# A change to a kernel

A Trainium2 kernel in Tile for eight cores. Each change is traced through the code before it is run; then its result is given, and at the end why.

## The inputs

From the reference program:

~~~python
kernel_name = 'mk_audio_tower_d1_tok_audfeat512_r4_2c1d9d'
~~~

The reference program's inputs, by name, type and shape, before any split over the cores:

~~~text
x: bfloat16 [8, 32, 750]
L0_tok_W_ve: bfloat16 [128, 32]
L0_tok_b_ve: bfloat16 [128]
L0_tok_W_lin: bfloat16 [128, 128]
L0_tok_b_lin: bfloat16 [128]
L0_attn_gamma: bfloat16 [128]
L0_attn_w_qkv: bfloat16 [128, 1536]
L0_attn_temperature: bfloat16 [8, 1, 1]
L0_attn_w_out: bfloat16 [512, 128]
L0_ffn_Wr: bfloat16 [128, 8]
L0_ffn_br: bfloat16 [8]
L0_ffn_W1: bfloat16 [8, 128, 512]
L0_ffn_b1: bfloat16 [8, 512]
L0_ffn_W2: bfloat16 [8, 512, 128]
L0_ffn_b2: bfloat16 [8, 128]
~~~

## The kernel

This version passes the check below. Lines that stand in the diff are not repeated here, as marked.

~~~python
import math
import concourse.bass as bass
import concourse.tile as tile
from concourse import mybir
from concourse.libnrt import (
    PhysicalAddress,
    get_dma_mask_from_physical,
    logical_to_physical_core_id,
)
BF = mybir.dt.bfloat16
F32 = mybir.dt.float32
ACT = mybir.ActivationFunctionType
OP = mybir.AluOpType
AX = mybir.AxisListType
T = 750
J = 6
PV = 125
D = 128
# ... lines 19 to 26 stand in the diff
    root = logical_to_physical_core_id(base, node, trn_type="TRN2")
    mine = arm.pa.phys
    mask = get_dma_mask_from_physical(mine, root)
    pa = PhysicalAddress.from_phys(root, node_id=node)
    total = 0
    for r in range(8):
        ph = logical_to_physical_core_id(base + r, node, trn_type="TRN2")
        total += bin(get_dma_mask_from_physical(ph, root)).count("1")
    return pa, mask, total
def kernel(tc: tile.TileContext, ins: dict, outs: list) -> None:
    nc = tc.nc
    x = ins["x"]
    w_ve, b_ve = ins["L0_tok_W_ve"], ins["L0_tok_b_ve"]
    w_lin, b_lin = ins["L0_tok_W_lin"], ins["L0_tok_b_lin"]
    gamma, w_qkv = ins["L0_attn_gamma"], ins["L0_attn_w_qkv"]
    temp, w_out = ins["L0_attn_temperature"], ins["L0_attn_w_out"]
    w_r, b_r = ins["L0_ffn_Wr"], ins["L0_ffn_br"]
    w1, b1, w2, b2 = ins["L0_ffn_W1"], ins["L0_ffn_b1"], ins["L0_ffn_W2"], ins["L0_ffn_b2"]
    out = outs[0][:, :, :]
    b_ve, b_lin, gamma, b_r = b_ve[:], b_lin[:], gamma[:], b_r[:]
# ... lines 47 to 226 stand in the diff
        nc.vector.tensor_tensor(t1[:], t1[:], qs[:].unsqueeze(2).broadcast_to([128, 4, 64]), OP.mult)
        ea = sb.tile([128, 4, 64], F32, name="ea")
        nc.scalar.activation(ea[:], t1[:], ACT.Exp)
        sm = sb.tile([128, 4], F32, name="sm")
        nc.vector.tensor_reduce(sm[:], ea[:], AX.X, OP.add)
        rs = sb.tile([128, 4], F32, name="rs")
# ... lines 233 to 349 stand in the diff
~~~

## The check

Each version is built for the chip and then run in the instruction-level simulator with its race detector on. The run must end, and the outputs must be finite and agree with the reference within bounds. A version can fail by a data race, a semaphore race, a deadlock, NaN or inf, wrong values, a read of memory that it has not written, or a refusal by the build. The simulator fills memory that was never written with NaN and refuses most reads of bytes that still belong to an earlier tile. Tile gives a tile its slot at its first write; tiles of one tag take their slots in the order in which the code first writes them, while other ready work may be reordered; a deadlock over slots is found when the kernel is built.

## Change 1, to the kernel above

~~~diff
--- before.py
+++ after.py
@@ -19,8 +19,6 @@
 E = 8
 def input_shard_spec():
     return {"x": (("core_a", "core_b", "hbm"), None, None)}
-def bcast_rows(ap, n):
-    return ap.broadcast(0, n) if ap.shape[0] == 1 else ap
 def root_route(arm):
     node = arm.node_id_4
     base = arm.logical - arm.logical % 8
@@ -47,180 +45,195 @@
     temp, w_r, w1, b1, w2, b2, w_out = temp[:, :, :], w_r[:, :], w1[:, :, :], b1[:, :], w2[:, :, :], b2[:, :], w_out[:, :]
     with (
         tc.sbuf_pool(name="sb", bufs=1) as sb,
-        tc.sbuf_pool(name="wk", bufs=6) as wk,
+        tc.sbuf_pool(name="wk", bufs=8) as wk,
         tc.psum_pool(name="pacc", bufs=1) as pacc,
-        tc.psum_pool(name="pu", bufs=3) as pu,
+        tc.psum_pool(name="pu", bufs=6) as pu,
     ):
-        def unit(dt=F32, n=512):
-            return pu.tile([128, 2, n], dt, name="u", tag="u")
-        xs2 = sb.tile([64, T], BF, name="xs2")
-        nc.sync.dma_start(out=xs2[0:32, :], in_=x[0, :, :])
-        nc.sync.dma_start(out=xs2[32:64, :], in_=x[0, :, :])
-        wve = sb.tile([128, 65], BF, name="wve")
+        def unit(dt=F32):
+            return pu.tile([128, 512 if dt == F32 else 1024], dt, name="u", tag="u")
+        nc.scalar.preload_act_table_set("natural_log_exp_and_others")
+        xx = sb.tile([128, T], BF, name="xx")
+        S = sb.tile([128, T], BF, name="S")
         wlin = sb.tile([128, 128], BF, name="wlin")
+        wve = sb.tile([128, 128], BF, name="wve")
+        bcol = sb.tile([128, 2], BF, name="bcol")
+        wqkv = sb.tile([128, 1536], BF, name="wqkv")
+        gam = sb.tile([128, 1], BF, name="gam")
+        tmp = sb.tile([128, 4], BF, name="tmp")
+        wout = sb.tile([128, 4, 128], BF, name="wout")
+        wr = sb.tile([128, 8], BF, name="wr")
+        wr127 = sb.tile([128, 8], BF, name="wr127")
+        w1t = sb.tile([128, E, 512], BF, name="w1t")
+        w1b = sb.tile([128, E, 512], BF, name="w1b")
+        w2t = sb.tile([128, E, 4, 128], BF, name="w2t")
+        b2t = sb.tile([128, 128], BF, name="b2t")
+        nc.sync.dma_start(out=xx[96:128, :], in_=x[0, :, :])
         nc.scalar.dma_start(out=wlin[:], in_=w_lin[:, :])
+        nc.sync.dma_start(out=xx[64:96, :], in_=x[0, :, :])
         nc.scalar.dma_start(out=wve[:, 0:32], in_=w_ve[:, :])
-        nc.scalar.dma_start(out=wve[:, 32:64], in_=w_ve[:, :])
-        nc.scalar.dma_start(out=wve[:, 64:65], in_=b_ve.unsqueeze(1))
-        blin = sb.tile([1, 128], BF, name="blin")
-        nc.scalar.dma_start(out=blin[:], in_=b_lin.unsqueeze(0))
-        gam = sb.tile([128, 1], BF, name="gam")
-        nc.scalar.dma_start(out=gam[:], in_=gamma.unsqueeze(1))
-        tmp = sb.tile([128, 4], BF, name="tmp")
+        nc.sync.dma_start(out=S[0:32, :], in_=x[0, :, :])
+        nc.sync.dma_start(out=S[32:64, 1:T], in_=x[0, :, 0:T - 1])
+        nc.gpsimd.dma_start(out=bcol[:, 0:1], in_=b_ve.unsqueeze(1))
+        nc.gpsimd.dma_start(out=bcol[:, 1:2], in_=b_lin.unsqueeze(1))
+        nc.sync.dma_start(out=wqkv[:], in_=w_qkv[:, :])
+        nc.gpsimd.dma_start(out=gam[:], in_=gamma.unsqueeze(1))
+        nc.sync.dma_start(out=wout[:], in_=w_out.rearrange("(p r) n -> r p n", r=128))
         tv = temp.rearrange("(p r) a b -> r (a b p)", r=2)
-        nc.scalar.dma_start(out=tmp[0:64, :], in_=tv[0:1, :].broadcast_to([64, 4]))
-        nc.scalar.dma_start(out=tmp[64:128, :], in_=tv[1:2, :].broadcast_to([64, 4]))
-        wqkv = sb.tile([128, 1536], BF, name="wqkv")
-        nc.sync.dma_start(out=wqkv[:], in_=w_qkv[:, :])
-        wout = sb.tile([128, 4, 128], BF, name="wout")
-        nc.sync.dma_start(out=wout[:], in_=w_out.rearrange("(p r) n -> r p n", r=128))
-        wr = sb.tile([128, 8], BF, name="wr")
-        nc.sync.dma_start(out=wr[0:127, :], in_=w_r[0:127, :])
-        nc.sync.dma_start(out=wr[127:128, :], in_=b_r.unsqueeze(0))
-        wr127 = sb.tile([128, 8], BF, name="wr127")
-        nc.sync.dma_start(out=wr127[0:127, :], in_=w_r[127:128, :].broadcast_to([127, 8]))
-        w1t = sb.tile([128, E, 512], BF, name="w1t")
-        nc.sync.dma_start(out=w1t[0:127, :, :], in_=w1.rearrange("e d f -> d e f")[0:127])
-        nc.sync.dma_start(out=w1t[127:128, :, :], in_=b1.unsqueeze(0))
-        w1b = sb.tile([128, E, 512], BF, name="w1b")
-        nc.sync.dma_start(out=w1b[0:127, :, :], in_=w1.rearrange("e d f -> d e f")[127:128].broadcast_to([127, 8, 512]))
-        w2t = sb.tile([128, E, 4, 128], BF, name="w2t")
-        nc.sync.dma_start(out=w2t[:], in_=w2.rearrange("e (p c) d -> p e c d", c=4))
-        b2t = sb.tile([8, 128], BF, name="b2t")
-        nc.sync.dma_start(out=b2t[:], in_=b2[:, :])
+        nc.sync.dma_start(out=tmp[0:64, :], in_=tv[0:1, :].broadcast_to([64, 4]))
+        nc.sync.dma_start(out=tmp[64:128, :], in_=tv[1:2, :].broadcast_to([64, 4]))
+        w1v = w1.rearrange("e d f -> d e f")
+        w2v = w2.rearrange("e (p c) d -> p e c d", c=4)
+        for q in (slice(0, 4), slice(4, 8)):
+            nc.sync.dma_start(out=w1t[0:127, q, :], in_=w1v[0:127, q])
+            nc.sync.dma_start(out=w1b[0:127, q, :], in_=w1v[127:128, q].broadcast_to([127, 4, 512]))
+            if q.start == 0:
+                nc.sync.dma_start(out=w1t[127:128, :, :], in_=b1.unsqueeze(0))
+                nc.sync.dma_start(out=wr[0:127, :], in_=w_r[0:127, :])
+                nc.sync.dma_start(out=wr[127:128, :], in_=b_r.unsqueeze(0))
+                nc.sync.dma_start(out=wr127[0:127, :], in_=w_r[127:128, :].broadcast_to([127, 8]))
+            nc.sync.dma_start(out=w2t[:, q, :, :], in_=w2v[:, q])
+        for i in range(3):
+            nc.sync.dma_start(out=b2t[32 * i:32 * i + 8, :], in_=b2[:, :])
         ones = sb.tile([128, 128], BF, name="ones")
         nc.vector.memset(ones[:], 1.0)
-        ident = sb.tile([128, 128], BF, name="ident")
-        nc.gpsimd.affine_select(out=ident[:], in_=ones[:], pattern=[[-1, 128]], compare_op=OP.is_equal,
+        idc = sb.tile([128, 256], BF, name="idc")
+        ident = idc[:, 0:128]
+        nc.gpsimd.affine_select(out=ident, in_=ones[:], pattern=[[-1, 128]], compare_op=OP.is_equal,
                                 fill=0.0, base=0, channel_multiplier=1)
-        c9 = sb.tile([64, T], BF, name="c9")
-        c9f = sb.tile([64, T], F32, name="c9f")
-        nc.gpsimd.memset(c9f[:], 0.9)
-        mhalf = sb.tile([128, 8], F32, name="mhalf")
-        nc.gpsimd.memset(mhalf[:], -0.5)
-        scol = sb.tile([65, 1], F32, name="scol")
-        nc.gpsimd.memset(scol[:], 0.05)
-        nc.gpsimd.memset(scol[64:65, :], 1.0)
-        e65 = sb.tile([1, 65], BF, name="e65")
-        nc.gpsimd.memset(e65[:], 0.0)
-        nc.gpsimd.memset(e65[:, 64:65], 1.0)
-        lnb = sb.tile([128, 1], F32, name="lnb")
-        nc.gpsimd.memset(lnb[:], 10.0 * math.log(2.0))
-        sel = sb.tile([8, E, 128], BF, name="sel")
-        nc.gpsimd.memset(sel[:], 1.0)
-        nc.gpsimd.affine_select(out=sel[:], in_=sel[:], pattern=[[-1, 8], [0, 128]], compare_op=OP.is_equal,
-                                fill=0.0, base=0, channel_multiplier=1)
-        S = sb.tile([65, J * 128], BF, name="S")
-        nc.gpsimd.memset(S[0:64, T:768], 0.0)
-        nc.gpsimd.memset(S[64:65, :], 1.0)
+        nc.vector.tensor_scalar(idc[:, 128:256], ident, -1.0 / 128, None, OP.add)
+        c9 = sb.tile([128, T], F32, name="c9")
+        nc.vector.memset(c9[:], 0.9)
+        scol = sb.tile([128, 1], F32, name="scol")
+        for i, v in enumerate((0.05, -0.05, -0.005, 0.005)):
+            nc.vector.memset(scol[32 * i:32 * i + 32, :], v)
+        lnb = sb.tile([128, 3], F32, name="lnb")
+        nc.vector.memset(lnb[:, 0:1], 10.0 * math.log(2.0))
+        nc.vector.memset(lnb[:, 1:2], 20.0 * math.log(2.0))
+        nc.vector.memset(lnb[:, 2:3], 1e-5)
+        x2 = sb.tile([128, J, 128], BF, name="x2")
+        nc.gpsimd.memset(x2[:], 0.0)
+        nc.gpsimd.memset(x2[:, :, 127:128], 1.0)
+        cwp = sb.tile([128, J, 32], BF, name="cwp")
+        nc.gpsimd.memset(cwp[:], 0.0)
+        for i in range(1, 4):
+            nc.gpsimd.tensor_copy(wve[:, 32 * i:32 * i + 32], wve[:, 0:32])
+        pt = unit()
+        nc.tensor.matmul(pt[:, 0:256], lhsT=wlin[:], rhs=idc[:], start=True, stop=True)
+        wlT = sb.tile([128, 256], BF, name="wlT")
+        nc.scalar.copy(wlT[:], pt[:, 0:256])
+        pw = unit()
+        nc.tensor.matmul(pw[:, 0:256], lhsT=wve[:], rhs=wlT[:], start=True, stop=True)
+        wc = sb.tile([128, 256], BF, name="wc")
+        nc.scalar.mul(wc[:], pw[:, 0:256], scol[:])
+        pb = unit()
+        nc.tensor.matmul(pb[0:1, 0:256], lhsT=bcol[:, 0:1], rhs=wlT[:], start=True, stop=False)
+        nc.tensor.matmul(pb[0:1, 0:256], lhsT=bcol[:, 1:2], rhs=idc[:], start=False, stop=True)
+        brow = sb.tile([1, 2, 3, 128], BF, name="brow")
+        for i in range(3):
+            nc.scalar.copy(brow[:, :, i, :], pb[0:1, 0:256].rearrange("a (k n) -> a k n", k=2))
+        gamf = sb.tile([128, 1], F32, name="gamf")
+        nc.gpsimd.tensor_copy(gamf[:], gam[:])
+        z0 = sb.tile([128, 1], F32, name="z0")
+        nc.vector.tensor_scalar(z0[96:128, :], xx[96:128, T - 2:T - 1], -90.0, None, OP.mult)
+        nc.vector.scalar_tensor_tensor(z0[96:128, :], xx[96:128, T - 1:T], 100.0, z0[96:128, :], OP.mult, OP.add)
+        nc.vector.tensor_tensor_scan(S[96:128, :][:, ::-1], c9[96:128, :], xx[96:128, :][:, ::-1], z0[96:128, :],
+                                     OP.mult, OP.add)
+        y0 = sb.tile([128, 1], F32, name="y0")
+        nc.vector.tensor_scalar(y0[64:96, :], xx[64:96, 0:1], 10.0, None, OP.mult)
+        nc.vector.tensor_scalar(S[64:96, 0:1], xx[64:96, 0:1], 10.0, None, OP.mult)
+        nc.scalar.copy(S[32:64, 0:1], S[0:32, 0:1])
+        H = T // 2
+        nc.vector.tensor_tensor_scan(S[64:96, 1:H], c9[64:96, 1:H], xx[64:96, 0:H - 1], y0[64:96, :], OP.mult, OP.add)
+        nc.vector.tensor_tensor_scan(S[64:96, H:T], c9[64:96, H:T], xx[64:96, H - 1:T - 1], S[64:96, H - 1:H],
+                                     OP.mult, OP.add)
+        Sv = S[:].rearrange("k (g p j) -> k g j p", g=2, j=3)
+        acc = pacc.tile([128, 2, 512], F32, name="acc")
+        def at(t_, j):
+            return t_[j // 3][:, (j % 3) * 128:(j % 3 + 1) * 128]
+        av = [acc[:, g, :] for g in range(2)]
+        hc = [unit(), unit()]
+        for g in range(2):
+            nc.tensor.matmul(hc[g][:, 0:384], lhsT=ones[0:1, :], rhs=brow[:, 1].rearrange("a b c -> a (b c)"),
+                             start=True, stop=False, skip_group_check=True)
+        ss = sb.tile([128, J], F32, name="ss")
+        vm = sb.tile([128, J], F32, name="vm")
+        vl = sb.tile([128, J], F32, name="vl")
+        r1 = sb.tile([128, J], F32, name="r1")
+        junk = sb.tile([128, 128], BF, name="junk")
+        xn = sb.tile([128, J, 128], BF, name="xn")
+        st = sb.tile([128, J, 6], F32, name="st")
+        cps = unit()
+        k = 1e-24 / 128
+        for g in range(2):
+            js = slice(3 * g, 3 * g + 3)
+            for j in range(3 * g, 3 * g + 3):
+                nc.tensor.matmul(at(hc, j)[0:PV], lhsT=Sv[:, g, j % 3, :], rhs=wc[:, 128:256], start=False,
+                                 stop=j % 3 == 2, skip_group_check=True)
+            for j in range(3 * g, 3 * g + 3):
+                nc.scalar.activation(junk[0:PV], at(hc, j)[0:PV], ACT.Square, accum_out=ss[0:PV, j:j + 1])
+            nc.vector.tensor_scalar(vm[0:PV, js], ss[0:PV, js], 1.0 / 128, 1e-5 * k, OP.mult, OP.max)
+            nc.scalar.activation(vl[0:PV, js], vm[0:PV, js], ACT.Ln, scale=float(2.0 ** 40))
+            nc.scalar.activation(r1[0:PV, js], vl[0:PV, js], ACT.Exp, scale=-0.5, bias=lnb[0:PV, 1:2])
+            nc.vector.tensor_tensor(xn[0:PV, js, :], hc[g][0:PV, 0:384].rearrange("a (b c) -> a b c", b=3),
+                                    r1[0:PV, js].unsqueeze(2).broadcast_to([PV, 3, 128]), OP.mult)
+            for j in range(3 * g, 3 * g + 3):
+                nc.tensor.matmul(cps[:, 0:128], lhsT=xn[0:PV, j, :], rhs=xn[0:PV, j, :], start=j == 0, stop=j == J - 1)
+        cmat = sb.tile([128, 128], BF, name="cmat")
+        nc.vector.tensor_scalar(cmat[:], cps[:, 0:128], gamf[:], None, OP.mult)
+        ck_ps, cq_ps = unit(), unit()
+        nc.tensor.matmul(ck_ps[:], lhsT=cmat[:], rhs=wqkv[:, 512:1024], start=True, stop=True)
+        nc.tensor.matmul(cq_ps[:], lhsT=cmat[:], rhs=wqkv[:, 0:512], start=True, stop=True)
+        cwk = sb.tile([128, 512], BF, name="cwk")
+        nc.scalar.mul(cwk[:], ck_ps[:], gamf[:])
+        prod = sb.tile([128, 1024], BF, name="prod")
+        nc.vector.scalar_tensor_tensor(prod[:, 0:512], cq_ps[:], gamf[:], wqkv[:, 0:512], OP.mult, OP.mult)
+        for g in range(2):
+            nc.tensor.matmul(acc[:, g, 0:384], lhsT=ones[0:1, :], rhs=brow[:, 0].rearrange("a b c -> a (b c)"),
+                             start=True, stop=False, skip_group_check=True)
+        for j in range(J):
+            nc.tensor.matmul(at(av, j)[0:PV], lhsT=Sv[:, j // 3, j % 3, :], rhs=wc[:, 0:128], start=False, stop=False,
+                             skip_group_check=True)
+        wvT = sb.tile([128, 4, 128], BF, name="wvT")
+        pv = unit(BF)
+        for p in range(4):
+            nc.tensor.transpose(pv[:, p * 128:(p + 1) * 128], wqkv[:, 1024 + p * 128:1024 + (p + 1) * 128], ident)
+        nc.scalar.copy(wvT[:].rearrange("a b c -> a (b c)"), pv[:, 0:512])
+        xnT = sb.tile([128, J, 128], BF, name="xnT")
+        xps = unit(BF)
+        for j in range(J):
+            nc.tensor.transpose(xps[:, j * 128:j * 128 + PV], xn[0:PV, j, :], idc[0:PV, 0:PV])
+        xpv = xps[:, 0:768].rearrange("a (b c) -> a b c", b=J)
+        nc.vector.tensor_copy(xnT[:, :, 0:PV], xpv[:, :, 0:PV])
+        nc.gpsimd.tensor_sub(wr[0:127, :], wr[0:127, :], wr127[0:127, :])
+        for e in range(E):
+            nc.gpsimd.tensor_sub(w1t[0:127, e, :], w1t[0:127, e, :], w1b[0:127, e, :])
         land = sb.tile([128, 8, 2, 384], BF, name="land")
         nc.gpsimd.memset(land[:], 0.0)
-        pt = unit(BF, 1024)
-        nc.tensor.transpose(pt[:, 0, 0:128], wlin[:], ident[:])
-        wlinT = sb.tile([128, 128], BF, name="wlinT")
-        nc.scalar.copy(wlinT[:], pt[:, 0, 0:128])
-        pw = unit()
-        nc.tensor.matmul(pw[0:65, 0, 0:128], lhsT=wve[:], rhs=wlinT[:], start=True, stop=False)
-        nc.tensor.matmul(pw[0:65, 0, 0:128], lhsT=e65[:], rhs=blin[:], start=False, stop=True)
-        wcf = sb.tile([65, 128], F32, name="wcf")
-        wsum = sb.tile([65, 1], F32, name="wsum")
-        nc.scalar.activation(wcf[:], pw[0:65, 0, 0:128], ACT.Identity, scale=scol[:], accum_out=wsum[:])
-        wc = sb.tile([65, 128], BF, name="wc")
-        nc.vector.tensor_copy(wc[:], wcf[:])
-        wmean = sb.tile([65, 1], F32, name="wmean")
-        nc.vector.tensor_scalar(wmean[:], wsum[:], 1.0 / 128, None, OP.mult)
-        wcc = sb.tile([65, 128], BF, name="wcc")
-        nc.vector.tensor_scalar(wcc[:], wcf[:], wmean[:], None, OP.subtract)
-        gamf = sb.tile([128, 1], F32, name="gamf")
-        nc.vector.tensor_copy(gamf[:], gam[:])
-        wq = sb.tile([128, 1536], BF, name="wq")
-        nc.vector.tensor_scalar(wq[:], wqkv[:], gamf[:], None, OP.mult)
-        pv = unit(BF, 1024)
+        nc.vector.tensor_tensor(prod[:, 512:1024], wqkv[:, 512:1024], cwk[:], OP.mult)
+        nr_ps, g_ps = unit(), unit()
+        for h in range(8):
+            p, r = h // 2, h % 2
+            nc.tensor.matmul(g_ps[r * 64:(r + 1) * 64, p * 64:(p + 1) * 64], lhsT=wqkv[:, h * 64:(h + 1) * 64],
+                             rhs=cwk[:, h * 64:(h + 1) * 64], start=p == 0, stop=p == 3, skip_group_check=True)
         for p in range(4):
-            nc.tensor.transpose(pv[:, 0, p * 128:(p + 1) * 128], wq[:, 1024 + p * 128:1024 + (p + 1) * 128], ident[:])
-        wvT = sb.tile([128, 4, 128], BF, name="wvT")
-        nc.scalar.copy(wvT[:].rearrange("a b c -> a (b c)"), pv[:, 0, 0:512])
-        expt = sb.tile([128, 4], F32, name="expt")
-        nc.scalar.activation(expt[:], tmp[:], ACT.Exp)
-        nc.vector.tensor_sub(wr[0:127, :], wr[0:127, :], wr127[0:127, :])
-        for e in range(E):
-            nc.gpsimd.tensor_sub(w1t[0:127, e, :], w1t[0:127, e, :], w1b[0:127, e, :])
-        d = sb.tile([64, T], F32, name="d")
-        nc.vector.memset(d[:, 0:1], 0.0)
-        nc.vector.tensor_sub(d[:, 1:T], xs2[:, 1:T], xs2[:, 0:T - 1])
-        d10 = sb.tile([64, 1], F32, name="d10")
-        nc.vector.tensor_scalar(d10[:], d[:, T - 1:T], 10.0, None, OP.mult)
-        nc.vector.tensor_tensor_scan(S[0:32, 0:T], c9f[0:32, :], d[0:32, :], 0.0, OP.mult, OP.add)
-        nc.vector.tensor_tensor_scan(S[32:64, 0:T][:, ::-1], c9f[32:64, :], d[32:64, :][:, ::-1], d10[32:64, :],
-                                     OP.mult, OP.add)
-        Sv = S[:].rearrange("k (p j) -> k j p", j=J)
-        acc = pacc.tile([128, 2, 512], F32, name="acc")
-        def at(t_, j):
-            return t_[:, j // 3, (j % 3) * 128:(j % 3 + 1) * 128]
-        hc = unit()
-        for j in range(J):
-            nc.tensor.matmul(at(hc, j), lhsT=Sv[:, j, :], rhs=wcc[:], start=j % 3 == 0, stop=j % 3 == 2)
-        for j in range(J):
-            nc.tensor.matmul(at(acc, j), lhsT=Sv[:, j, :], rhs=wc[:], start=j % 3 == 0, stop=False,
-                             skip_group_check=True)
-        ss = sb.tile([128, J], F32, name="ss")
-        junk = sb.tile([128, 128], BF, name="junk")
-        for j in range(J):
-            nc.scalar.activation(junk[:], at(hc, j), ACT.Square, accum_out=ss[:, j:j + 1])
-        k = 1e-24 / 128
-        vt = sb.tile([128, J], F32, name="vt")
-        nc.vector.tensor_scalar(vt[:], ss[:], k / 128, 1e-5 * k, OP.mult, OP.add)
-        vm = sb.tile([128, J], F32, name="vm")
-        nc.vector.scalar_tensor_tensor(vm[:], ss[:], 1.0 / 128, vt[:], OP.mult, OP.max)
-        r1 = sb.tile([128, J], F32, name="r1")
-        nc.gpsimd.tensor_tensor(r1[:], vm[:], mhalf[:, 0:J], OP.pow)
-        xn = sb.tile([128, J, 128], BF, name="xn")
-        for j in range(J):
-            if j % 2:
-                nc.scalar.mul(xn[:, j, :], at(hc, j), r1[:, j:j + 1])
-            else:
-                nc.vector.tensor_scalar(xn[:, j, :], at(hc, j), r1[:, j:j + 1], None, OP.mult)
-        cps = unit()
-        for j in range(J):
-            nc.tensor.matmul(cps[:, 0, 0:128], lhsT=xn[0:PV, j, :], rhs=xn[0:PV, j, :], start=j == 0, stop=j == J - 1)
-        cmat = sb.tile([128, 128], BF, name="cmat")
-        nc.vector.tensor_copy(cmat[:], cps[:, 0, 0:128])
-        xps = unit(BF, 1024)
-        for j in range(J):
-            nc.tensor.transpose(xps[:, 0, j * 128:(j + 1) * 128], xn[:, j, :], ident[:])
-        xnT = sb.tile([128, J, 128], BF, name="xnT")
-        nc.vector.tensor_copy(xnT[:].rearrange("a b c -> a (b c)"), xps[:, 0, 0:768])
-        cw_ps = unit()
-        for s in range(2):
-            nc.tensor.matmul(cw_ps[:, s, :], lhsT=cmat[:], rhs=wq[:, s * 512:(s + 1) * 512], start=True, stop=True)
-        cwk = sb.tile([128, 512], BF, name="cwk")
-        nc.scalar.copy(cwk[:], cw_ps[:, 1, :])
-        prod = sb.tile([128, 1024], BF, name="prod")
-        nc.vector.tensor_tensor(prod[:, 0:512], wq[:, 0:512], cw_ps[:, 0, :], OP.mult)
-        nc.vector.tensor_tensor(prod[:, 512:1024], wq[:, 512:1024], cwk[:], OP.mult)
-        at_ps = unit()
-        nrm = at_ps[:, 0, 0:260]
-        for p in range(4):
-            nc.tensor.matmul(at_ps[:, 0, 256 + p:257 + p], lhsT=prod[:, p * 128:(p + 1) * 128], rhs=ones[:, 0:1],
+            nc.tensor.matmul(nr_ps[:, 256 + p:257 + p], lhsT=prod[:, p * 128:(p + 1) * 128], rhs=ones[:, 0:1],
                              start=p == 0, stop=False, skip_group_check=True)
         kv = prod[:, 512:1024].rearrange("q (p r e) -> q r p e", r=2, e=64)
         for r in range(2):
-            nc.tensor.matmul(at_ps[r * 64:(r + 1) * 64, 0, 0:256], lhsT=ones[:, 0:64], rhs=kv[:, r], start=False,
+            nc.tensor.matmul(nr_ps[r * 64:(r + 1) * 64, 0:256], lhsT=ones[:, 0:64], rhs=kv[:, r], start=False,
                              stop=True, skip_group_check=True)
-        for h in range(8):
-            p, r = h // 2, h % 2
-            nc.tensor.matmul(at_ps[r * 64:(r + 1) * 64, 1, p * 64:(p + 1) * 64], lhsT=wq[:, h * 64:(h + 1) * 64],
-                             rhs=cwk[:, h * 64:(h + 1) * 64], start=p == 0, stop=p == 3, skip_group_check=True)
         nm = sb.tile([128, 260], F32, name="nm")
-        nc.vector.tensor_scalar(nm[:], nrm, 1e-24, None, OP.max)
+        nc.vector.tensor_scalar(nm[:], nr_ps[:, 0:260], 1e-24, None, OP.max)
         nl = sb.tile([128, 260], F32, name="nl")
         nc.scalar.activation(nl[:], nm[:], ACT.Ln, scale=float(2.0 ** 20))
         rn = sb.tile([128, 260], F32, name="rn")
-        nc.scalar.activation(rn[:], nl[:], ACT.Exp, scale=-0.5, bias=lnb[:])
+        nc.scalar.activation(rn[:], nl[:], ACT.Exp, scale=-0.5, bias=lnb[:, 0:1])
+        expt = sb.tile([128, 4], F32, name="expt")
+        nc.scalar.activation(expt[:], tmp[:], ACT.Exp)
+        t1 = sb.tile([128, 4, 64], F32, name="t1")
+        nc.vector.tensor_tensor(t1[:].rearrange("a b c -> a (b c)"), g_ps[:, 0:256], rn[:, 0:256], OP.mult)
         qs = sb.tile([128, 4], F32, name="qs")
         nc.vector.scalar_tensor_tensor(qs[:], rn[:, 256:260], 8.0, expt[:], OP.mult, OP.mult)
-        t1 = sb.tile([128, 4, 64], F32, name="t1")
-        nc.vector.tensor_tensor(t1[:].rearrange("a b c -> a (b c)"), at_ps[:, 1, 0:256], rn[:, 0:256], OP.mult)
         mx = sb.tile([128, 4], F32, name="mx")
         nc.vector.tensor_reduce(mx[:], t1[:], AX.X, OP.max)
         nc.vector.tensor_tensor(t1[:], t1[:], mx[:].unsqueeze(2).broadcast_to([128, 4, 64]), OP.subtract)
@@ -233,117 +246,144 @@
         nc.vector.reciprocal(rs[:], sm[:])
         en = sb.tile([128, 4, 64], BF, name="en")
         nc.vector.tensor_tensor(en[:], ea[:], rs[:].unsqueeze(2).broadcast_to([128, 4, 64]), OP.mult)
-        u_ps = unit()
+        u_ps = [unit(), unit()]
         for p in range(4):
             for r in range(2):
                 q = slice(r * 64, (r + 1) * 64)
-                nc.tensor.matmul(u_ps[q, r, p * 128:(p + 1) * 128], lhsT=en[q, p, :], rhs=wout[q, p, :],
-                                 start=p == 0, stop=p == 3, skip_group_check=True)
+                nc.tensor.matmul(u_ps[p // 2][q, (p % 2) * 128:(p % 2 + 1) * 128], lhsT=en[q, p, :],
+                                 rhs=wout[q, p, :], start=p % 2 == 0, stop=p % 2 == 1, skip_group_check=True)
         um = sb.tile([128, 4, 128], BF, name="um")
-        nc.scalar.copy(um[0:64].rearrange("a b c -> a (b c)"), u_ps[0:64, 0, :])
-        nc.vector.tensor_copy(um[64:128].rearrange("a b c -> a (b c)"), u_ps[64:128, 1, :])
+        nc.scalar.copy(um[:, 0:2].rearrange("a b c -> a (b c)"), u_ps[0][:, 0:256])
+        nc.vector.tensor_copy(um[:, 2:4].rearrange("a b c -> a (b c)"), u_ps[1][:, 0:256])
         m_ps = unit()
         for p in range(4):
-            nc.tensor.matmul(m_ps[:, 0, 0:128], lhsT=wvT[:, p, :], rhs=um[:, p, :], start=p == 0, stop=p == 3)
+            nc.tensor.matmul(m_ps[:, 0:128], lhsT=wvT[:, p, :], rhs=um[:, p, :], start=p == 0, stop=p == 3)
         mm = sb.tile([128, 128], BF, name="mm")
-        nc.vector.tensor_copy(mm[:], m_ps[:, 0, 0:128])
-        for j in range(J):
-            nc.tensor.matmul(at(acc, j), lhsT=xnT[:, j, :], rhs=mm[:], start=False, stop=False, skip_group_check=True)
-        st = sb.tile([128, J, 6], F32, name="st")
+        nc.vector.tensor_scalar(mm[:], m_ps[:, 0:128], gamf[:], None, OP.mult)
         mv = sb.tile([128, J, 2], F32, name="mv")
-        for j in range(J):
-            nc.vector.bn_stats(st[:, j, :], at(acc, j))
-            nc.vector.bn_aggr(mv[:, j, :], st[:, j, :])
-        ve = sb.tile([128, J], F32, name="ve")
-        nc.vector.tensor_scalar(ve[:], mv[:, :, 1], 1e-5, None, OP.add)
+        l2v = sb.tile([128, J], F32, name="l2v")
         r2 = sb.tile([128, J], F32, name="r2")
-        nc.gpsimd.tensor_tensor(r2[:], ve[:], mhalf[:, 0:J], OP.pow)
-        x2 = sb.tile([128, J, 128], BF, name="x2")
         nb = sb.tile([128, J], F32, name="nb")
-        nc.vector.scalar_tensor_tensor(nb[:], mv[:, :, 0], -1.0, r2[:], OP.mult, OP.mult)
-        for j in range(J):
-            if j % 2:
-                nc.scalar.activation(x2[:, j, 0:127], at(acc, j)[:, 0:127], ACT.Identity, scale=r2[:, j:j + 1],
-                                     bias=nb[:, j:j + 1])
-            else:
-                nc.vector.tensor_scalar(x2[:, j, 0:127], at(acc, j)[:, 0:127], mv[:, j, 0:1], r2[:, j:j + 1],
-                                        OP.subtract, OP.mult)
-        nc.gpsimd.memset(x2[:, :, 127:128], 1.0)
-        x2ps = unit(BF, 1024)
-        for j in range(J):
-            nc.tensor.transpose(x2ps[:, 0, j * 128:(j + 1) * 128], x2[:, j, :], ident[:])
-        x2T = sb.tile([128, J * 128], BF, name="x2T")
-        nc.vector.tensor_copy(x2T[:], x2ps[:, 0, 0:768])
-        lg_ps = unit()
-        for j in range(J):
-            nc.tensor.matmul(lg_ps[:, 0, j * 8:(j + 1) * 8], lhsT=x2T[:, j * 128:(j + 1) * 128], rhs=wr[:],
-                             start=j == 0, stop=j == J - 1, skip_group_check=True)
+        x2T = sb.tile([128, J, 128], BF, name="x2T")
+        m1 = sb.tile([128, J], F32, name="m1")
+        m2 = sb.tile([128, J], F32, name="m2")
+        es = sb.tile([128, J], F32, name="es")
+        er = sb.tile([128, J], F32, name="er")
         lg = sb.tile([128, J, 8], F32, name="lg")
-        nc.vector.tensor_copy(lg[:].rearrange("a b c -> a (b c)"), lg_ps[:, 0, 0:48])
-        m1 = sb.tile([128, J], F32, name="m1")
-        nc.vector.tensor_reduce(m1[:], lg[:], AX.X, OP.max)
-        nc.vector.tensor_tensor(lg[:], lg[:], m1[:].unsqueeze(2).broadcast_to([128, J, 8]), OP.subtract)
         ex = sb.tile([128, J, 8], F32, name="ex")
-        nc.scalar.activation(ex[:], lg[:], ACT.Exp)
-        l2 = sb.tile([128, J, 8], F32, name="l2")
-        nc.vector.tensor_scalar(l2[:], lg[:], 0.0, -1e30, OP.is_ge, OP.mult)
-        nc.vector.tensor_tensor(l2[:], l2[:], lg[:], OP.add)
-        m2 = sb.tile([128, J], F32, name="m2")
-        nc.vector.tensor_reduce(m2[:], l2[:], AX.X, OP.max)
+        e2 = sb.tile([128, J, 8], F32, name="e2")
         mk = sb.tile([128, J, 8], F32, name="mk")
-        nc.vector.tensor_tensor(mk[:], lg[:], m2[:].unsqueeze(2).broadcast_to([128, J, 8]), OP.is_ge)
-        es = sb.tile([128, J], F32, name="es")
-        nc.vector.tensor_reduce(es[:], ex[:], AX.X, OP.add)
-        er = sb.tile([128, J], F32, name="er")
-        nc.vector.reciprocal(er[:], es[:])
-        nc.vector.tensor_tensor(mk[:], mk[:], ex[:], OP.mult)
-        cw = sb.tile([128, J, 8], BF, name="cw")
-        nc.vector.tensor_tensor(cw[:], mk[:], er[:].unsqueeze(2).broadcast_to([128, J, 8]), OP.mult)
-        ct_ps = unit(BF, 1024)
-        for j in range(J):
-            nc.tensor.transpose(ct_ps[0:8, 0, j * 128:(j + 1) * 128], cw[:, j, :], ident[:])
-        cwT = sb.tile([8, J * 128], BF, name="cwT")
-        nc.scalar.copy(cwT[:], ct_ps[0:8, 0, 0:768])
-        for j in range(J):
-            nc.tensor.matmul(at(acc, j), lhsT=cwT[:, j * 128:(j + 1) * 128], rhs=b2t[:], start=False, stop=False,
-                             skip_group_check=True)
-        xe = sb.tile([128, E, 768], BF, name="xe")
-        for e in range(E):
-            bc = unit()
-            for g in range(2):
-                nc.tensor.matmul(bc[:, g, 0:384], lhsT=sel[:, e, :], rhs=cwT[:, g * 384:(g + 1) * 384], start=True,
-                                 stop=True)
-            nc.vector.tensor_tensor(xe[:, e, :].rearrange("a (g n) -> a g n", g=2),
-                                    x2T[:].rearrange("a (g n) -> a g n", g=2), bc[:, :, 0:384], OP.mult)
-        osb = sb.tile([128, 2, 384], BF, name="osb")
-        with tc.collective(replica_groups=[list(range(8))], shared_outs=[land[:]], sems=2) as cc:
-            n = 0
-            for g in range(2):
-                for e in range(E):
-                    for c2 in range(2):
-                        u = unit()
-                        for i in range(2):
-                            c = c2 * 2 + i
-                            nc.tensor.matmul(u[:, i, 0:384], lhsT=w1t[:, e, c::4],
-                                             rhs=xe[:, e, g * 384:(g + 1) * 384], start=True, stop=True)
-                        hT = wk.tile([128, 2, 384], BF, name="hT")
-                        if n % 8 in (0, 2, 4, 6, 7):
-                            nc.scalar.activation(hT[:], u[:, :, 0:384], ACT.Relu)
-                        else:
-                            nc.vector.tensor_scalar(hT[:], u[:, :, 0:384], 0.0, None, OP.max)
-                        n += 1
-                        for i in range(2):
-                            c = c2 * 2 + i
-                            for jj in range(3):
-                                nc.tensor.matmul(acc[:, g, jj * 128:(jj + 1) * 128],
-                                                 lhsT=hT[:, i, jj * 128:(jj + 1) * 128], rhs=w2t[:, e, c, :],
-                                                 start=False, stop=e == E - 1 and c == 3, skip_group_check=True)
-                nc.vector.tensor_copy(osb[:, g, :], acc[:, g, 0:384])
+        def gate(g):
+            js = slice(3 * g, 3 * g + 3)
+            rng = range(3 * g, 3 * g + 3)
+            for j in rng:
+                nc.tensor.matmul(at(av, j)[0:PV], lhsT=xnT[:, j, 0:PV], rhs=mm[:], start=False, stop=False,
+                                 skip_group_check=True)
+            for j in rng:
+                nc.vector.bn_stats(st[0:PV, j, :], at(av, j)[0:PV])
+                nc.vector.bn_aggr(mv[0:PV, j, :], st[0:PV, j, :])
+            nc.scalar.activation(l2v[0:PV, js], mv[0:PV, js, 1], ACT.Ln, bias=lnb[0:PV, 2:3])
+            nc.scalar.activation(r2[0:PV, js], l2v[0:PV, js], ACT.Exp, scale=-0.5)
+            for j in rng:
+                nc.vector.tensor_scalar(x2[0:PV, j, 0:127], at(av, j)[0:PV, 0:127], mv[0:PV, j, 0:1],
+                                        r2[0:PV, j:j + 1], OP.subtract, OP.mult)
+            ps = unit(BF)
+            for j in rng:
+                nc.tensor.transpose(ps[:, (j % 3) * 128:(j % 3 + 1) * 128], x2[:, j, :], ident)
+            nc.scalar.copy(x2T[:, js, :].rearrange("a b c -> a (b c)"), ps[:, 0:384])
+            lp = unit()
+            for j in rng:
+                nc.tensor.matmul(lp[:, (j % 3) * 8:(j % 3) * 8 + 8], lhsT=x2T[:, j, :], rhs=wr[:], start=j % 3 == 0,
+                                 stop=j % 3 == 2, skip_group_check=True)
+            lv = lp[:, 0:24].rearrange("a (b c) -> a b c", b=3)
+            def bc(t_):
+                return t_[:, js].unsqueeze(2).broadcast_to([128, 3, 8])
+            nc.vector.tensor_reduce(m1[:, js], lv, AX.X, OP.max)
+            nc.vector.tensor_tensor(lg[:, js], lv, bc(m1), OP.subtract)
+            nc.scalar.activation(ex[:, js], lg[:, js], ACT.Exp)
+            nc.vector.scalar_tensor_tensor(e2[:, js], ex[:, js], 1.0, ex[:, js], OP.is_lt, OP.mult)
+            nc.vector.tensor_reduce(m2[:, js], e2[:, js], AX.X, OP.max)
+            nc.vector.tensor_reduce(es[:, js], ex[:, js], AX.X, OP.add)
+            nc.vector.reciprocal(er[:, js], es[:, js])
+            nc.vector.tensor_tensor(mk[:, js], ex[:, js], bc(m2), OP.is_ge)
+            nc.vector.tensor_tensor(e2[:, js], ex[:, js], bc(er), OP.mult)
+            nc.vector.tensor_tensor(cwp[:, js, 0:8], mk[:, js], e2[:, js], OP.mult)
+        cwT = sb.tile([128, 2, 128], BF, name="cwT")
+        def bias2(g):
+            ps = unit(BF)
+            nc.tensor.transpose(ps[0:96, 0:128], cwp[:, 3 * g:3 * g + 3, :].rearrange("a b c -> a (b c)"), ident)
+            nc.scalar.copy(cwT[0:96, g, :], ps[0:96, 0:128])
+            for i in range(3):
+                q = slice(32 * i, 32 * i + 8)
+                nc.tensor.matmul(at(av, 3 * g + i), lhsT=cwT[q, g, :], rhs=b2t[q, :], start=False, stop=False,
+                                 skip_group_check=True)
+        xe = sb.tile([128, E, J, 128], BF, name="xe")
+        cnt = [0]
+        def scaled(e, j0, n):
+            ps = unit()
+            for i in range(n):
+                nc.tensor.matmul(ps[:, i * 128:(i + 1) * 128],
+                                 lhsT=cwp[:, j0 + i, e:e + 1].broadcast_to([128, 128]), rhs=ident, start=i == 0,
+                                 stop=i == n - 1, skip_group_check=True)
+            nc.vector.tensor_tensor(xe[:, e, j0:j0 + n].rearrange("a b c -> a (b c)"),
+                                    x2T[:, j0:j0 + n].rearrange("a b c -> a (b c)"), ps[:, 0:n * 128], OP.mult)
+        def expert(e, j0, n):
+            nt = n * 128
+            per = 512 // nt
+            for c0 in range(0, 4, per):
+                u = unit()
+                for i in range(per):
+                    nc.tensor.matmul(u[:, i * nt:(i + 1) * nt], lhsT=w1t[:, e, c0 + i::4],
+                                     rhs=xe[:, e, j0:j0 + n].rearrange("a b c -> a (b c)"), start=i == 0,
+                                     stop=i == per - 1, skip_group_check=True)
+                hT = wk.tile([128, 512], BF, name="hT")
+                if cnt[0] % 8 in (0, 1, 3, 4, 6):
+                    nc.scalar.activation(hT[:, 0:per * nt], u[:, 0:per * nt], ACT.Relu)
+                else:
+                    nc.vector.tensor_scalar(hT[:, 0:per * nt], u[:, 0:per * nt], 0.0, None, OP.max)
+                cnt[0] += 1
+                for i in range(per):
+                    for jj in range(n):
+                        nc.tensor.matmul(at(av, j0 + jj), lhsT=hT[:, i * nt + jj * 128:i * nt + (jj + 1) * 128],
+                                         rhs=w2t[:, e, c0 + i, :], start=False, stop=e == E - 1 and c0 + i == 3,
+                                         skip_group_check=True)
+        osb = sb.tile([128, J, 128], BF, name="osb")
+        ov = out.rearrange("r (g p j) n -> g p r j n", g=2, j=3)
+        lv4 = land[:].rearrange("p r g (j n) -> p r g j n", j=3)
+        with tc.collective(replica_groups=[list(range(8))], shared_outs=[land[:]], sems=3) as cc:
+            def ship(i, j0, n):
+                g, jl = j0 // 3, j0 % 3
+                nc.vector.tensor_copy(osb[:, j0:j0 + n].rearrange("a b c -> a (b c)"),
+                                      av[g][:, jl * 128:(jl + n) * 128])
                 for arm in tc.SwitchCoreId([mybir.EngineType.Pool], n=256):
                     pa, mask, total = root_route(arm)
-                    cc.remote_dma(land[:, arm.logical % 8, g, :], osb[:, g, :], remote_sem=cc.sems[g],
-                                  pid=pa.pnc, routing_id=pa.rid, dma_engine_mask=mask)
+                    dst = land[:, :, g, jl * 128:(jl + n) * 128]
+                    cc.remote_dma(dst[:, arm.logical % 8], osb[:, j0:j0 + n].rearrange("a b c -> a (b c)"),
+                                  remote_sem=cc.sems[i], pid=pa.pnc, routing_id=pa.rid, dma_engine_mask=mask)
                     if arm.logical % 8 == 0:
-                        cc.wait_inc(cc.sems[g], total, acquire=[land[:, :, g, :]])
-                ov = out.rearrange("r (p j) n -> p r (j n)", j=J)
-                nc.sync.dma_start(out=ov[:, :, g * 384:(g + 1) * 384], in_=land[0:PV, :, g, :])
+                        cc.wait_inc(cc.sems[i], total, acquire=[dst])
+                nc.sync.dma_start(out=ov[g][:, :, jl:jl + n, :], in_=lv4[0:PV, :, g, jl:jl + n, :])
+            gate(0)
+            scaled(0, 0, 3)
+            scaled(1, 0, 3)
+            for e in range(E):
+                if e + 2 < E:
+                    scaled(e + 2, 0, 3)
+                expert(e, 0, 3)
+                if e == 1:
+                    bias2(0)
+                    gate(1)
+                    bias2(1)
+            scaled(0, 3, 2)
+            ship(0, 0, 3)
+            for e in range(E):
+                if e + 1 < E:
+                    scaled(e + 1, 3, 2)
+                expert(e, 3, 2)
+            scaled(0, 5, 1)
+            ship(1, 3, 2)
+            for e in range(E):
+                if e + 1 < E:
+                    scaled(e + 1, 5, 1)
+                expert(e, 5, 1)
+            ship(2, 5, 1)
~~~

### Trace

1. The diff, hunk by hunk.
 - `bcast_rows` is removed. It is not used in the printed code.
 - Pools: `wk` goes to 8 buffers. `pu` goes to 6 one-bank units beside the two banks of `acc`.
 - Loads: `xx`, `S`, `bcol`, a `b2t` copied at partitions 0, 32 and 64, and weight halves.
 - Constants: `idc`, `c9`, `scol`, `lnb`, and early memsets of `x2` and `cwp`.
 - Front end: the difference signal `d` is replaced by scans of x itself plus raw and shifted x rows, with scales `(0.05, -0.05, -0.005, 0.005)`. Biases go through `brow`.
 - Attention: gamma is moved out of `wqkv`. PSUM units are split.
 - Experts: `gate`, `bias2`, `scaled`, `expert`, and three `ship` calls with `sems=3`.

2. PSUM space and slots. `acc` is [128,2,512] fp32, 4 KiB or two banks, and six units of 2 KiB make eight banks. The first writes run pt, pw, pb, hc0, hc1, cps, filling six slots, and ck then takes the slot of pt. Could ck wait for something behind it? The last reader of pt is the copy into `wlT`, which comes earlier, so the slot frees. Later, `scaled` frees its unit by a VectorE multiply and `expert` by its relu. Neither needs a later unit.

3. Accumulation groups. Each `hc[g]` has its own bank and is opened by a K=1 matmul over 384 columns and 128 partitions with `start=True`; the three per-j matmuls follow with `start=False`. The Trainium skill's PSUM page says a matmul without the first flag adds where the bit is set, so bias plus product is formed. `acc[:, g, 0:384]` is opened the same way, and rows 125..127 hold the finite bias. In `nr_ps` the p=0 column starts over all partitions, and the `start=False` matmuls over 0:256 overwrite cleared bits. The `u_ps` groups start at p%2==0 separately for rows 0..63 and 64..127.

4. Unwritten bytes. `xx` rows 0..63 are never written; reads name only 64:96 and 96:128. `xn` rows 125..127 are unwritten; the transposes read `xn[0:PV, j, :]`, and `xnT` is used only as `0:PV`. `x2` is fully memset and then column 127 set to 1, so the 128-row transpose reads written data. `cwp` columns 8..31 are zero before the 96-column transpose. `cwT` is read at rows 0..7, 32..39 and 64..71, all inside the written 0:96, and `b2t` has the same rows loaded.

5. Operand legality. The scans keep data0, data1, initial and output all at 64:96 or all at 96:128, so quadrants agree. GpSimd reads only SBUF (`gam`, `wve`, weights). Each VectorE operation with two tensors takes at most one from PSUM, for example `cq_ps` with `wqkv`. BF transposes write BF units.

6. Expert loops. For n=3, nt=384 and per=1, so four hT tiles. For n=2, nt=256 and per=2. For n=1, nt=128 and per=4, with c0=0 only. The slice `w1t[:, e, c0 + i::4]` pairs with `w2t[:, e, c0 + i, :]`, matching "(p c)" with c=4. The last stop falls at e=7, c=3. In `scaled`, the broadcast column of `cwp` against the identity gives `out[m,n] = cwp[n]`, as required.

7. Collective. Ships use sems 0, 1 and 2, each with one `wait_inc` of `total`, so no semaphore is shared. Destinations are columns 0:384 of g=0, then 0:256 and 256:384 of g=1, which are disjoint. Token order is 375g+3p+j in both `Sv` and `ov`. Bank 1 is read by ship 1 while `expert(e, 5, 1)` follows on it; tracked dependencies order the two engines.

8. Gamma algebra. `cmat` carries gamma on rows, and `ck` and `cq` are C·γ·W. `cwk` multiplies by γ again and `prod` does likewise, while `mm` scales its input dimension. This equals the old `wq` form. For routing, the maximum has ex=1, and `is_lt` drops it to find the second.

9. Forward scan. The old form was s[0]=0, s[t]=0.9s[t-1]+x[t]-x[t-1]. The new form is x[t]-0.1G[t], with G[0]=10x[0] and G[t]=0.9G[t-1]+x[t-1]. At t=1: G=9x0+x0=10x0, giving x1-x0, which agrees. The weights 0.05 and -0.005 fit.

10. Backward scan. Old: the initial state is `d10`=10d with d=x[T-1]-x[T-2], so R[T-1]=0.9·10d+d=10d. New: R[t]=0.1Z[t]-x[t-1] and Z[t]=0.9Z[t+1]+x[t]; the recursion matches in the interior, and at t=0 the copied column gives d[0]=0. Does the starting value match? The lines give z0=-90x[T-2]+100x[T-1], and the scan multiplies it by 0.9 first. So Z[T-1]=90x[T-1]-81x[T-2]+x[T-1]=91x[T-1]-81x[T-2]. Then R[T-1]=9.1x[T-1]-8.1x[T-2]-x[T-2]=9.1d. The old value is 10d. Having 0.1Z[T-1]-x[T-2]=10d needs Z[T-1]=100x[T-1]-90x[T-2]: the code supplies the wanted value at T-1 as the state before T-1.

11. Size of the miss. The error in R is 0.9d at the last token, 0.81d at the next, then times 0.9 per step; at 20 tokens back it is about 0.11d. The main term there is 10d·0.9^k, so those rows carry a 9 percent error in their largest backward feature. It reaches h through `scol`=0.005 on Z, that is 0.05·0.9d before the weights. Normalisation removes part of a common scale, but the residual in `acc` keeps it. The check's bounds and the weight scales are not printed.

12. Weighing. Slots, banks, semaphores and coverage close, and all values stay finite. The only fault found is the starting state of the reversed scan, present on every schedule. It yields finite, deterministic deviations in the last tokens. The forecast is wrong values, with real doubt whether the bounds absorb them.

Verdict before the run: it gives wrong values (chance of passing: 42 in 100).

### Result

The version failed with a data race.

~~~text
concourse.bass_interp.WorkerRaceCondition: Worker process crashed during simulation: 1 (exit code 1), 2 (exit code 1), 3 (exit code 1), 4 (exit code 1), 5 (exit code 1), 6 (exit code 1), 7 (exit code 1), 8 (exit code 1)
Worker 1 raised bass_rust.PsumBankConflict: PSUM bank conflict (core 0): PE WRITE(acc_199) and the earlier PE WRITE(acc_199) both use PSUM bank 0, partitions 0-31, and nothing orders them: the earlier instruction is PE instruction #238 and engine PE is only synchronized with PE instructions through #218. PSUM collision: two Tensor Engine matmuls from different row tiles (stationary operands at SBUF partitions 0 and 32, tiling mode 32x128) write the same PSUM bank quadrant (partitions 0-127 and 0-127) without ordering. The PE array runs different row tiles of one tiling mode concurrently; on tr [cut]
Prior Instruction I-475 :  PE Matmult wait:S[DMAHW4_88]>=48 out=[dt.float32@acc_199_set:[[1024, 128], [1, 128]]] in=[dt.bfloat16@b2t_121_set:[[128, 8], [1, 128]], dt.bfloat16@cwT_357_set:[[256, 8], [1, 128]]] start_tensor_calc=False stop_tensor_calc=False tile_size=(32, 128) tile_position=(0, 0) ldweights=False  layer=timed_kernel
Current Instruction I-476 :  PE Matmult wait:S[DMAHW5_88]>=48 out=[dt.float32@acc_199_set+128:[[1024, 128], [1, 128]]] in=[dt.bfloat16@b2t_121_set+4096:[[128, 8], [1, 128]], dt.bfloat16@cwT_357_set+8192:[[256, 8], [1, 128]]] start_tensor_calc=False stop_tensor_calc=False tile_size=(32, 128) tile_position=(32, 0) ldweights=False  layer=timed_kernel
Prior Instruction Traceback:
File "kernel.py", line 374, in kernel
bias2(0)
File "kernel.py", line 318, in bias2
nc.tensor.matmul(at(av, 3 * g + i), lhsT=cwT[q, g, :], rhs=b2t[q, :], start=False, stop=False,
~~~

## Trying a fix

The message names two PE writes to `acc` in PSUM bank 0: I-475 with its stationary operand at SBUF partition 0 and I-476 at partition 32, both in tiling mode 32x128, on output partitions 0-127. PE is synchronized only through #218, so nothing orders them against earlier instruction #238. The text is cut after "on tr". In `bias2(0)`, `q = slice(32 * i, 32 * i + 8)` sends i=0, 1 and 2 to row tiles 0, 32 and 64, while `at(av, 3 * g + i)` stays in one bank. Disjoint columns do not help, because row tiles can run concurrently. The separate matmuls on the slices of the packed 96-row transpose set this off; `bias2(1)` repeats it in bank 1. A repair must put every bias stationary operand in one row tile. Three transposes to rows 0:8 do so. The `u_ps` pairs use row tiles 0 and 64 but write disjoint quadrants, so they stay.

~~~diff
--- before.py
+++ after.py
@@ -93,6 +93,5 @@
                 nc.sync.dma_start(out=wr127[0:127, :], in_=w_r[127:128, :].broadcast_to([127, 8]))
             nc.sync.dma_start(out=w2t[:, q, :, :], in_=w2v[:, q])
-        for i in range(3):
-            nc.sync.dma_start(out=b2t[32 * i:32 * i + 8, :], in_=b2[:, :])
+        nc.sync.dma_start(out=b2t[0:8, :], in_=b2[:, :])
         ones = sb.tile([128, 128], BF, name="ones")
         nc.vector.memset(ones[:], 1.0)
@@ -309,13 +308,13 @@
             nc.vector.tensor_tensor(e2[:, js], ex[:, js], bc(er), OP.mult)
             nc.vector.tensor_tensor(cwp[:, js, 0:8], mk[:, js], e2[:, js], OP.mult)
-        cwT = sb.tile([128, 2, 128], BF, name="cwT")
+        cwT = sb.tile([8, 2, 384], BF, name="cwT")
         def bias2(g):
             ps = unit(BF)
-            nc.tensor.transpose(ps[0:96, 0:128], cwp[:, 3 * g:3 * g + 3, :].rearrange("a b c -> a (b c)"), ident)
-            nc.scalar.copy(cwT[0:96, g, :], ps[0:96, 0:128])
             for i in range(3):
-                q = slice(32 * i, 32 * i + 8)
-                nc.tensor.matmul(at(av, 3 * g + i), lhsT=cwT[q, g, :], rhs=b2t[q, :], start=False, stop=False,
-                                 skip_group_check=True)
+                nc.tensor.transpose(ps[0:8, i * 128:(i + 1) * 128], cwp[:, 3 * g + i, 0:8], ident)
+            nc.scalar.copy(cwT[:, g, :], ps[0:8, 0:384])
+            for i in range(3):
+                nc.tensor.matmul(at(av, 3 * g + i), lhsT=cwT[:, g, i * 128:(i + 1) * 128], rhs=b2t[0:8, :],
+                                 start=False, stop=False, skip_group_check=True)
         xe = sb.tile([128, E, J, 128], BF, name="xe")
         cnt = [0]
~~~

All six bias matmuls now use row tile 0, so neither `acc` bank receives writes from different row tiles here. The three transposes fill 384 of the 1024 columns of one unit, and `cwT` grows by 1 KiB per partition, which adds little space risk. The race hid the comparison of values: step 10's starting state is still too small by one scan step, and only the unprinted bounds decide whether it shows. That risk outweighs the others. Chance of passing: 57 in 100.

The patched version gave wrong values.

~~~text
AssertionError: relative error 2.208648e-02 > 2e-2
assert 0.022086481107285314 < 0.02
~~~

### A second try, on top of the first

The run shows the first fault gone: no bank conflict is reported, and the comparison it hid now fails with relative error 2.208648e-02 against the bound 2e-2. The wrong starting state that step 10 found now shows. Writing a=x[T-1] and b=x[T-2], the old scan ends at R[T-1]=10(a-b), so Z[T-1] must be 100a-90b. The scan computes Z[T-1]=0.9*z0+a, which requires z0=110a-100b. The change's two `z0` lines give 100a-90b, the value wanted after the first step, so the scan delivers 91a-81b. Their factors must become -100.0 and 110.0. Correcting them restores the whole tail, because every later reversed step inherits that state. The forward `y0` is right: 0.9*10x[0]+x[0] gives G[1]=10x[0]. It stays unchanged.

~~~diff
--- before.py
+++ after.py
@@ -134,6 +134,6 @@
         nc.gpsimd.tensor_copy(gamf[:], gam[:])
         z0 = sb.tile([128, 1], F32, name="z0")
-        nc.vector.tensor_scalar(z0[96:128, :], xx[96:128, T - 2:T - 1], -90.0, None, OP.mult)
-        nc.vector.scalar_tensor_tensor(z0[96:128, :], xx[96:128, T - 1:T], 100.0, z0[96:128, :], OP.mult, OP.add)
+        nc.vector.tensor_scalar(z0[96:128, :], xx[96:128, T - 2:T - 1], -100.0, None, OP.mult)
+        nc.vector.scalar_tensor_tensor(z0[96:128, :], xx[96:128, T - 1:T], 110.0, z0[96:128, :], OP.mult, OP.add)
         nc.vector.tensor_tensor_scan(S[96:128, :][:, ::-1], c9[96:128, :], xx[96:128, :][:, ::-1], z0[96:128, :],
                                      OP.mult, OP.add)
~~~

With z0=110a-100b the scan gives Z[T-1]=100a-90b, hence R[T-1]=10(a-b), as in the passing kernel. Only two constants change, so order, slots and semaphores stay as they were. The miss was barely above 2e-2, and removing the tail's systematic error should bring it under. The remaining risk is bfloat16 rounding in the larger `S` values or the fused weights, which may carry much of the measured error. Chance of passing: 83 in 100.

The patched version passed the check.

The last run confirms that both repairs together pass; the patched version was not run on a chip. Both are cures: the bias operands share row tile 0, and the reversed scan starts from the old form's state. Given up is the single packed transpose per group. Columns 8..31 of `cwp` and rows 8..127 of `b2t` are now unused. The first try's "nothing orders them against earlier instruction #238" is loose to the point of error: #238 is I-475 itself, and I-476 is the write left unordered. Its "A repair must put every bias stationary operand in one row tile" is too strict: an ordering between writes of different row tiles would also remove the collision.

## Why change 1 failed

The deciding rule stands in the Trainium skill's PSUM page: different row tiles may not access one PSUM bank at the same time, and software must order them. What the page measured, and what the message names, is a clash on one bank and quadrant. Between these TensorE writes to one bank of `acc` Tile leaves only queue order, which does not keep two row tiles apart. Before the change `cwT` was [8, J * 128], so every bias matmul read rows 0..7.

The hazard is real on a chip: that page records error 1004 at four or more columns per matmul, and these write 128 (this kernel not run there).

The second rule: a scan's initial value is the state before its first step.

The trace in hindsight. Step 4 is true but stopped short. It quoted the right place, "`cwT` is read at rows 0..7, 32..39 and 64..71", but asked only whether the bytes were written. Steps 3 and 5 checked accumulation flags and operand memories and never asked which row tile of the array a start partition selects.

Steps 10 and 11 found a real deviation, and the runs settle what step 11 left open: with the race gone the relative error exceeded the bound, and the patched version, which differs from that run only in the two `z0` factors, passed. The forecast of wrong values was thus right about the second fault and missed the one met first. Step 12 is false where it says that banks close: step 2 had only counted banks and slots, and the writes of `bias2` into one bank of `acc` were unordered. The starting state was thus the only fault found, not the only one present. Step 11's 9 percent holds for the tail term alone: at 20 tokens back 10d·0.9^k is about 1.2d, and the backward feature there also sums the nearer differences, the nearest with weight 1.

To carry over. When a change spreads small-contraction matmuls over different row tiles of one tiling mode, check whether any two that nothing orders write the same PSUM bank and quadrant: such writes need separate banks, separate quadrants, one row tile or an ordering between them, even for disjoint columns. A race can hide a wrong value, so mend a deviation that the arithmetic has already shown.
